# A change to a kernel

A Trainium2 kernel in Tile. Each change is traced through the code before it is run; then its result is given, and at the end why.

## The inputs

The reference program's inputs, by name, type and shape:

~~~text
L0_attn_x: float32 [16, 512, 128]
L0_attn_Wq: float32 [128, 128]
L0_attn_Wk: float32 [128, 32]
L0_attn_Wv: float32 [128, 32]
L0_attn_Wo: float32 [128, 128]
L0_ffn_Win: float32 [128, 64]
L0_ffn_bin_: float32 [64]
L0_ffn_W1: float32 [64, 16]
L0_ffn_b1: float32 [64, 16]
L0_ffn_W2: float32 [64, 16]
L0_ffn_b2: float32 [64]
L0_ffn_Wout: float32 [64, 128]
L0_ffn_bout: float32 [128]
L1_attn_W_toP: float32 [128, 64]
L1_attn_W_U: float32 [128, 64, 4]
L1_attn_W_F: float32 [128, 64]
L1_attn_W_V: float32 [64, 4]
L1_attn_W_lam: float32 [64, 64]
L1_attn_B_mat: float32 [64, 64]
L1_attn_C_mat: float32 [64, 64]
L1_attn_W_fromP: float32 [64, 128]
L1_ffn_gate_w: float32 [8, 128]
L1_ffn_w1: float32 [8, 128, 512]
L1_ffn_w2: float32 [8, 512, 128]
~~~

## The kernel

This version passes the check below.

~~~python
from contextlib import ExitStack
import concourse.bass as bass
import concourse.tile as tile
from concourse import mybir
from concourse.masks import make_causal_mask, make_identity
from concourse._compat import with_exitstack
F32 = mybir.dt.float32
U32 = mybir.dt.uint32
BF16 = mybir.dt.bfloat16
AF = mybir.ActivationFunctionType
ALU = mybir.AluOpType
AX = mybir.AxisListType
P = 128
S = 512
NT = S // P
D = 128
M = 64
HALF = 8
HD = 8
NR = 4
NG = 4
NH = NR * NG
NQP = 10
MXR = 96
E = 8
F = 512
NF = F // P
CAP = 128
EPS = 1e-5
NEG = -1.0e30
@with_exitstack
def tile_macaron(
    ctx: ExitStack,
    tc: tile.TileContext,
    x_in, wq_in, wk_in, wv_in, wo_in,
    win_in, bin_in, kw1_in, kb1_in, kw2_in, kb2_in, wout_in, bout_in,
    wtop_in, wu_in, wf_in, wvv_in, wlam_in, bmat_in, cmat_in, wfrom_in,
    gate_in, mw1_in, mw2_in,
    rope_in, rows_in,
    out,
):
    nc = tc.nc
    B = x_in.shape[0]
    PSUM = bass.MemoryType.PSUM
    const = ctx.enter_context(tc.tile_pool(name="const", bufs=1))
    x = []
    for b in range(B):
        xt = const.tile([P, NT, D], F32, name=f"x{b}")
        nc.sync.dma_start(out=xt, in_=x_in[b].rearrange("(c p) d -> p c d", p=P))
        x.append(xt)
    xnd = [tc.dram_tile([S, D], F32, name=f"xnd{b}") for b in range(B)]
    ident = const.tile([P, P], F32, name="ident")
    make_identity(nc, ident)
    mhalf = const.tile([P, NT], F32, name="mhalf")
    nc.gpsimd.memset(mhalf, -0.5)
    gate_sb = const.tile([E, D], F32, name="gate_sb")
    nc.scalar.dma_start(out=gate_sb, in_=gate_in)
    gateT = const.tile([D, E], F32, name="gateT")
    scores = const.tile([P, NT, B, E], F32, name="scores")
    probs = const.tile([P, NT, B * E], F32, name="probs")
    tokT = const.tile([CAP, B * E], F32, name="tokT")
    tokI = const.tile([CAP, B * E], U32, name="tokI")
    gainT = const.tile([CAP, B * E], F32, name="gainT")
    def layernorm(small, xt, dst):
        st = small.tile([P, NT, 6], F32, name="ln_st")
        mv = small.tile([P, NT, 2], F32, name="ln_mv")
        for c in range(NT):
            nc.vector.bn_stats(out=st[:, c, :], in_=xt[:, c, :])
        for c in range(NT):
            nc.vector.bn_aggr(out=mv[:, c, :], in_=st[:, c, :])
        ve = small.tile([P, NT], F32, name="ln_ve")
        nc.vector.tensor_scalar_add(ve, mv[:, :, 1], EPS)
        rstd = small.tile([P, NT], F32, name="ln_rstd")
        nc.gpsimd.tensor_tensor(rstd, ve, mhalf, ALU.pow)
        for c in range(NT):
            nc.vector.tensor_scalar(
                dst[:, c, :], xt[:, c, :], mv[:, c, 0:1], rstd[:, c : c + 1],
                ALU.subtract, ALU.mult,
            )
    def transposed(psum, tag, src, dst, copy):
        ps = psum.tile([P, NT, P], F32, name="ps_t", tag=tag)
        for c in range(NT):
            nc.tensor.transpose(ps[:, c, :], src[:, c, :], ident)
        copy(dst, ps.rearrange("p c q -> p (c q)"))
    def gate_scores(psum, tag, xnT, b):
        ps = psum.tile([P, NT, E], F32, name="ps_g", tag=tag)
        for c in range(NT):
            nc.tensor.matmul(ps[:, c, :], lhsT=xnT[:, bass.ts(c, P)], rhs=gateT, start=True, stop=True)
        nc.vector.tensor_copy(scores[:, :, b, :], ps)
    with ExitStack() as ph:
        cst = ph.enter_context(tc.tile_pool(name="p1_const", bufs=1))
        small = ph.enter_context(tc.tile_pool(name="p1_small", bufs=4))
        w2p = ph.enter_context(tc.tile_pool(name="p1_w2", bufs=2))
        w1p = ph.enter_context(tc.tile_pool(name="p1_w1", bufs=1))
        hp = ph.enter_context(tc.tile_pool(name="p1_h", bufs=4))
        ptp = ph.enter_context(tc.tile_pool(name="p1_pt", bufs=2))
        mm = ph.enter_context(tc.tile_pool(name="p1_mm", bufs=2, space=PSUM))
        kap = ph.enter_context(tc.tile_pool(name="p1_ka", bufs=1, space=PSUM))
        scp = ph.enter_context(tc.tile_pool(name="p1_sc", bufs=5, space=PSUM))
        win = cst.tile([D, 2, M], F32, name="win")
        binc = cst.tile([P, 1], F32, name="binc")
        kw1 = cst.tile([P, HALF], F32, name="kw1")
        kb1 = cst.tile([P, HALF], F32, name="kb1")
        kw2 = cst.tile([P, HALF], F32, name="kw2")
        for a in range(2):
            rows = slice(a * M, (a + 1) * M)
            cols = slice(a * HALF, (a + 1) * HALF)
            nc.scalar.dma_start(out=win[:, a, :], in_=win_in)
            nc.scalar.dma_start(out=binc[rows, :], in_=bin_in.unsqueeze(1))
            nc.scalar.dma_start(out=kw1[rows, :], in_=kw1_in[:, cols])
            nc.scalar.dma_start(out=kb1[rows, :], in_=kb1_in[:, cols])
            nc.scalar.dma_start(out=kw2[rows, :], in_=kw2_in[:, cols])
        kb2 = cst.tile([M, 1], F32, name="kb2")
        nc.scalar.dma_start(out=kb2, in_=kb2_in.unsqueeze(1))
        wout = cst.tile([P, D], F32, name="wout")
        for a in range(2):
            nc.scalar.dma_start(out=wout[a * M : (a + 1) * M, :], in_=wout_in)
        bout = cst.tile([1, D], F32, name="bout")
        nc.scalar.dma_start(out=bout, in_=bout_in.unsqueeze(0))
        rbias = cst.tile([P, HALF], F32, name="rbias")
        nc.vector.scalar_tensor_tensor(rbias, in0=kw1, scalar=binc, in1=kb1, op0=ALU.mult, op1=ALU.add)
        w2w = cst.tile([P, HALF, D], F32, name="w2w")
        for u in range(HALF):
            nc.vector.tensor_scalar(w2w[:, u, :], wout, kw2[:, u : u + 1], 0.5, ALU.mult, ALU.mult)
        ones = cst.tile([1, P], F32, name="ones1")
        nc.gpsimd.memset(ones, 1.0)
        kcr = cst.tile([1, D], F32, name="kcr")
        kcst = cst.tile([P, NT, D], F32, name="kcst")
        KR = NR * HD
        wq = cst.tile([D, NH, HD], F32, name="wq")
        nc.scalar.dma_start(out=wq, in_=wq_in.rearrange("k (h d) -> k h d", d=HD))
        wk = cst.tile([D, 2, NR, HD], F32, name="wk")
        nc.scalar.dma_start(out=wk[:, 0, :, :], in_=wk_in.rearrange("k (h d) -> k h d", d=HD))
        wv = cst.tile([D, KR], F32, name="wv")
        nc.scalar.dma_start(out=wv, in_=wv_in)
        wo = cst.tile([D, D], F32, name="wo")
        nc.scalar.dma_start(out=wo, in_=wo_in)
        rope = cst.tile([P, 2, S], F32, name="rope")
        nc.scalar.dma_start(out=rope, in_=rope_in)
        hh = HD // 2
        wqr = cst.tile([D, NH, HD], F32, name="wqr")
        nc.vector.tensor_copy(wqr[:, :, 0:hh], wq[:, :, hh:HD])
        nc.vector.tensor_copy(wqr[:, :, hh:HD], wq[:, :, 0:hh])
        nc.vector.tensor_copy(wk[:, 1, :, 0:hh], wk[:, 0, :, hh:HD])
        nc.vector.tensor_copy(wk[:, 1, :, hh:HD], wk[:, 0, :, 0:hh])
        identb = cst.tile([P, P], BF16, name="identb")
        make_identity(nc, identb)
        causal = cst.tile([P, P], BF16, name="causal")
        make_causal_mask(nc, causal, NEG)
        QP, KP = [], []
        for i in range(NQP):
            t = cst.tile([P, NG, S], BF16, name=f"qp{i}")
            nc.gpsimd.memset(t[MXR - 32 : MXR, :, :], 0.0)
            QP.append(t)
        for i in range(3):
            t = cst.tile([P, NR, S], BF16, name=f"kp{i}")
            nc.vector.memset(t[MXR - 32 : MXR, :, :], 0.0)
            nc.vector.memset(t[MXR : MXR + 3, :, :], 1.0)
            KP.append(t)
        ROWS = slice(0, MXR + 3)
        def packed(b):
            return [QP[(NR * b + r) % NQP] for r in range(NR)], KP[b % 3]
        psg = mm.tile([D, E], F32, name="ps_gate", tag="mm")
        nc.tensor.transpose(psg, gate_sb, ident[0:E, 0:E])
        nc.vector.tensor_copy(gateT, psg)
        psc = mm.tile([1, D], F32, name="ps_kc", tag="mm")
        nc.tensor.matmul(psc, lhsT=kb2, rhs=wout[0:M, :], start=True, stop=True)
        nc.vector.tensor_add(kcr, psc, bout)
        psc = mm.tile([P, D], F32, name="ps_kc2", tag="mm")
        nc.tensor.matmul(psc, lhsT=ones, rhs=kcr, start=True, stop=True)
        for c in range(NT):
            nc.vector.tensor_scalar_mul(kcst[:, c, :], psc, 0.5)
        def kan(b):
            xl = w2p.tile([P, NT, D], F32, name="kan_x")
            layernorm(small, x[b], xl)
            yield
            xT = w2p.tile([D, S], F32, name="kan_xT")
            transposed(mm, "mm", xl, xT, nc.scalar.copy)
            yield
            nc.gpsimd.tensor_tensor(x[b], x[b], kcst, ALU.add)
            ps = mm.tile([P, S], F32, name="ps_s", tag="mm")
            nc.tensor.matmul(ps, lhsT=win.rearrange("d a m -> d (a m)"), rhs=xT, start=True, stop=True)
            sk = w1p.tile([P, S], F32, name="kan_s")
            nc.vector.tensor_copy(sk, ps)
            yield
            po = kap.tile([P, NT, D], F32, name="ps_ko")
            for u in range(HALF):
                h = hp.tile([P, S], F32, name="kan_h")
                nc.scalar.activation(h, sk, AF.Relu, bias=rbias[:, u : u + 1], scale=kw1[:, u : u + 1])
                for c in range(NT):
                    nc.tensor.matmul(po[:, c, :], lhsT=h[:, bass.ts(c, P)], rhs=w2w[:, u, :],
                                     start=(u == 0 and c == 0), stop=(u == HALF - 1), skip_group_check=True)
                yield
            nc.vector.tensor_add(x[b], po, x[b])
            yield
        def parts(src, r, dst, copies):
            copies(dst[:, 0, :], src)
            nc.gpsimd.tensor_tensor(r, src, dst[:, 0, :], ALU.subtract)
            copies(dst[:, 1, :], r)
            nc.vector.tensor_tensor(dst[:, 2, :], r, dst[:, 1, :], ALU.subtract)
        def pack(to, scr, rows, first):
            for i in range(3):
                for j in range(3):
                    w = scr[i if first else j][rows]
                    k = (i * 3 + j) * HD
                    nc.sync.dma_start(out=to[k : k + HD, :, :], in_=w.rearrange("(h d) t -> d h t", d=HD))
        def attn_in(b, st):
            xl = w2p.tile([P, NT, D], F32, name="kan_x")
            layernorm(small, x[b], xl)
            yield
            xT = w2p.tile([D, S], F32, name="kan_xT")
            transposed(mm, "mm", xl, xT, nc.scalar.copy)
            yield
            pa = mm.tile([P, S], F32, name="ps_pa", tag="mm")
            nc.tensor.matmul(pa, lhsT=wq.rearrange("k h d -> k (h d)"), rhs=xT, start=True, stop=True)
            ta = w1p.tile([P, S], F32, name="rope_a")
            nc.vector.tensor_mul(ta, pa, rope[:, 0, :])
            pb = mm.tile([P, S], F32, name="ps_pb", tag="mm")
            nc.tensor.matmul(pb, lhsT=wqr.rearrange("k h d -> k (h d)"), rhs=xT, start=True, stop=True)
            tb = w1p.tile([P, S], F32, name="rope_b")
            nc.vector.tensor_mul(tb, pb, rope[:, 1, :])
            q = w1p.tile([P, S], F32, name="q")
            nc.gpsimd.tensor_tensor(q, ta, tb, ALU.add)
            yield
            pk = mm.tile([2 * KR, S], F32, name="ps_pk", tag="mm")
            nc.tensor.matmul(pk, lhsT=wk.rearrange("k w h d -> k (w h d)"), rhs=xT, start=True, stop=True)
            ka = w1p.tile([KR, S], F32, name="rope_ka")
            nc.vector.tensor_mul(ka, pk[0:KR, :], rope[0:KR, 0, :])
            kb = w1p.tile([KR, S], F32, name="rope_kb")
            nc.vector.tensor_mul(kb, pk[KR : 2 * KR, :], rope[KR : 2 * KR, 1, :])
            k = w1p.tile([KR, S], F32, name="k")
            nc.gpsimd.tensor_tensor(k, ka, kb, ALU.add)
            yield
            kpart = w1p.tile([KR, 3, S], BF16, name="kpart")
            parts(k, ka, kpart, nc.vector.tensor_copy)
            qp, kp = packed(b)
            scr = tc.dram_tile([3, KR, S], BF16, name=f"ks{b}")
            nc.sync.dma_start(out=scr.rearrange("i p t -> p i t"), in_=kpart)
            pack(kp, scr, slice(0, KR), False)
            yield
            qpart = w1p.tile([P, 3, S], BF16, name="qpart")
            parts(q, ta, qpart, nc.scalar.copy)
            scr = tc.dram_tile([3, P, S], BF16, name=f"qs{b}")
            nc.sync.dma_start(out=scr.rearrange("i p t -> p i t"), in_=qpart)
            yield
            for r in range(NR):
                while taken[0] < NR * b + r - NQP + 1:
                    yield
                pack(qp[r], scr, slice(32 * r, 32 * r + 32), True)
                yield
            pv = mm.tile([P, NT, KR], F32, name="ps_v", tag="mm")
            for c in range(NT):
                nc.tensor.matmul(pv[:, c, :], lhsT=xT[:, bass.ts(c, P)], rhs=wv, start=True, stop=True)
            va = w2p.tile([P, NT, NR, 32], F32, name="va")
            nc.gpsimd.memset(va[:, :, :, HD:32], 0.0)
            nc.gpsimd.memset(va[:, :, :, HD : HD + 1], 1.0)
            nc.vector.tensor_copy(va[:, :, :, 0:HD], pv.rearrange("p c (r d) -> p c r d", d=HD))
            st["va"] = va
            yield
        def stage_in(b, st):
            yield from kan(b)
            yield from attn_in(b, st)
        BANKS = [(3, (0,)), (3, (1,)), (3, (2,)), (3, (3,)), (2, (0,)), (2, (1,)), (2, (2,)), (2, (3,)),
                 (1, (0, 1)), (1, (2, 3)), (0, (0, 1, 2, 3))]
        def in_bank(ps, gs):
            return ps.rearrange("p (u w) -> p u w", w=S // len(gs))
        def maxima(b, st):
            qp, kp = packed(b)
            for half in range(2):
                mneg = w2p.tile([P, NT, NH // 2], F32, name="mneg")
                for r in (2 * half, 2 * half + 1):
                    for c, gs in BANKS:
                        n = (c + 1) * P
                        v = in_bank(scp.tile([P, S], F32, name="ps_sc", tag="sc"), gs)
                        nc.tensor.matmul(v[:, :, n - P : n], lhsT=identb,
                                         rhs=causal.unsqueeze(1).to_broadcast([P, len(gs), P]),
                                         start=True, stop=False, skip_group_check=True)
                        for u, g in enumerate(gs):
                            nc.tensor.matmul(v[:, u, 0:n], lhsT=qp[r][0 : 9 * HD, g, bass.ts(c, P)],
                                             rhs=kp[0 : 9 * HD, r, 0:n],
                                             start=False, stop=(u == len(gs) - 1), skip_group_check=True)
                        h = (r % 2) * NG + gs[0]
                        nc.vector.tensor_reduce(mneg[:, c, h : h + len(gs)], v[:, :, 0:n], AX.X, ALU.max, negate=True)
                        yield
                max_rows(b, half, mneg)
        def max_rows(b, half, mneg):
            H2 = NH // 2
            ms = w2p.tile([P, NT, 3, H2], BF16, name="ms")
            r = w2p.tile([P, NT, H2], F32, name="ms_r")
            nc.vector.tensor_copy(ms[:, :, 0, :], mneg)
            nc.vector.tensor_sub(r, mneg, ms[:, :, 0, :])
            nc.vector.tensor_copy(ms[:, :, 1, :], r)
            nc.vector.tensor_sub(ms[:, :, 2, :], r, ms[:, :, 1, :])
            pm = mm.tile([3 * H2, NT, P], BF16, name="ps_m", tag="mm")
            for c in range(NT):
                nc.tensor.transpose(pm[:, c, :], ms[:, c, :, :].rearrange("p i h -> p (i h)"), identb)
            mr = w2p.tile([3 * H2, S], BF16, name="mr")
            nc.vector.tensor_copy(mr, pm.rearrange("p c q -> p (c q)"))
            scr = tc.dram_tile([3, H2, S], BF16, name=f"ms{b}_{half}")
            nc.sync.dma_start(out=scr.rearrange("i h t -> (i h) t"), in_=mr)
            for k in range(2):
                nc.sync.dma_start(out=packed(b)[0][2 * half + k][MXR : MXR + 3, :, :],
                                  in_=scr[:, k * NG : (k + 1) * NG, :])
        OFF = [0, 512, 896, 1152]
        def weights(b, st):
            qp, kp = packed(b)
            st["pt"] = {}
            for r in range(NR):
                pt = ptp.tile([P, NG, 1280], F32, name="pt")
                st["pt"][r] = pt
                for c, gs in BANKS:
                    c = NT - 1 - c
                    n = S - c * P
                    v = in_bank(scp.tile([P, S], F32, name="ps_st", tag="sc"), gs)
                    for u, g in enumerate(gs):
                        nc.tensor.matmul(v[:, u, 0:n], lhsT=kp[ROWS, r, bass.ts(c, P)],
                                         rhs=qp[r][ROWS, g, c * P : S], start=True, stop=True)
                    o = pt[:, gs[0] : gs[0] + len(gs), OFF[c] : OFF[c] + n]
                    nc.scalar.activation(o, v[:, :, 0:n], AF.Exp, scale=HD ** -0.5)
                    dg = o[:, :, 0:P]
                    nc.gpsimd.affine_select(out=dg, in_=dg, compare_op=ALU.is_ge, fill=0.0, base=0,
                                            pattern=[[0, len(gs)], [1, P]], channel_multiplier=-1)
                    if c == NT - 1:
                        taken[0] = NR * b + r + 1
                    yield
        def outputs(b, st, r):
            pt, va, y = st["pt"].pop(r), st["va"], st["y"]
            po = mm.tile([P, S], F32, name="ps_av", tag="mm")
            for c in range(NT):
                n = S - c * P
                for g in range(NG):
                    nc.tensor.matmul(po[32 * g : 32 * g + 32, c * P : S], lhsT=va[:, c, r, :],
                                     rhs=pt[:, g, OFF[c] : OFF[c] + n], start=(c == 0), stop=(c == NT - 1))
                yield
            oT = w1p.tile([P, NT, P], F32, name="oT")
            nc.scalar.copy(oT.rearrange("p c q -> p (c q)"), po)
            pq = mm.tile([P, NT, NG, 32], F32, name="ps_oq", tag="mm")
            for c in range(NT):
                nc.tensor.transpose(pq[:, c, :, :].rearrange("p r w -> p (r w)"), oT[:, c, :], ident)
            rd = small.tile([P, NT, NG, 1], F32, name="rden")
            nc.vector.reciprocal(rd, pq[:, :, :, HD : HD + 1])
            nc.vector.tensor_mul(y[:, :, r, :, :], pq[:, :, :, 0:HD], rd.to_broadcast([P, NT, NG, HD]))
            yield
        def stage_out(b, st):
            yT = w1p.tile([P, S], F32, name="yT")
            transposed(mm, "mm", st["y"].rearrange("p c r g d -> p c (r g d)"), yT, nc.scalar.copy)
            yield
            po = mm.tile([P, NT, D], F32, name="ps_o", tag="mm")
            for c in range(NT):
                nc.tensor.matmul(po[:, c, :], lhsT=yT[:, bass.ts(c, P)], rhs=wo, start=True, stop=True)
            nc.vector.tensor_add(x[b], po, x[b])
            yield
            yield from kan(b)
            xn = w2p.tile([P, NT, D], F32, name="kan_x")
            layernorm(small, x[b], xn)
            nc.sync.dma_start(out=xnd[b].rearrange("(c p) d -> p c d", p=P), in_=xn)
            yield
            xT = w2p.tile([D, S], F32, name="kan_xT")
            transposed(mm, "mm", xn, xT, nc.scalar.copy)
            gate_scores(mm, "mm", xT, b)
            yield
        def step(g):
            return g is not None and next(g, g) is not g
        def run(g):
            while step(g):
                pass
        def sides(b):
            if b + 2 < B:
                yield from stage_in(b + 2, sts[b + 2])
            if b > 0:
                yield from stage_out(b - 1, sts[b - 1])
        taken = [0]
        sts = [dict() for _ in range(B)]
        run(stage_in(0, sts[0]))
        run(maxima(0, sts[0]))
        run(stage_in(1, sts[1]))
        for b in range(B):
            sts[b]["y"] = w2p.tile([P, NT, NR, NG, HD], F32, name="y")
            wts = weights(b, sts[b])
            mxs = maxima(b + 1, sts[b + 1]) if b + 1 < B else None
            side = sides(b)
            av = None
            for r in range(NR):
                for _ in BANKS:
                    step(wts)
                    step(mxs)
                    step(av)
                    step(side)
                run(av)
                av = outputs(b, sts[b], r)
            run(mxs)
            run(av)
            run(side)
        run(stage_out(B - 1, sts[B - 1]))
    wexp = ctx.enter_context(tc.tile_pool(name="wexp", bufs=1))
    mw1 = wexp.tile([D, E, F], F32, name="mw1")
    mw2 = wexp.tile([P, E, NF, D], F32, name="mw2")
    for e in range(E):
        nc.scalar.dma_start(out=mw1[:, e, :], in_=mw1_in[e])
        nc.sync.dma_start(out=mw2[:, e, :, :], in_=mw2_in[e].rearrange("(c p) d -> p c d", p=P))
    def experts(last):
        with ExitStack() as ph:
            cst = ph.enter_context(tc.tile_pool(name="moe_const", bufs=1))
            gp = ph.enter_context(tc.tile_pool(name="moe_g", bufs=3))
            wp = ph.enter_context(tc.tile_pool(name="moe_w", bufs=2))
            hp = ph.enter_context(tc.tile_pool(name="moe_h", bufs=3))
            mm = ph.enter_context(tc.tile_pool(name="moe_mm", bufs=2, space=PSUM))
            php = ph.enter_context(tc.tile_pool(name="moe_ph", bufs=2, space=PSUM))
            pyp = ph.enter_context(tc.tile_pool(name="moe_py", bufs=2, space=PSUM))
            pacc = ph.enter_context(tc.tile_pool(name="moe_acc", bufs=2, space=PSUM))
            iota = cst.tile([P, S], F32, name="iota")
            nc.gpsimd.iota(iota, pattern=[[1, S]], base=0, channel_multiplier=0,
                           allow_small_or_imprecise_dtypes=True)
            mx = cst.tile([P, NT * B], F32, name="mx")
            sc3 = scores.rearrange("p c b e -> p (c b) e")
            pr3 = probs.rearrange("p c (b e) -> p (c b) e", e=E)
            nc.vector.tensor_reduce(mx, sc3, AX.X, ALU.max)
            nc.vector.tensor_sub(pr3, sc3, mx.unsqueeze(2).to_broadcast([P, NT * B, E]))
            nc.scalar.activation(pr3, pr3, AF.Exp)
            sm = cst.tile([P, NT * B], F32, name="sm")
            nc.vector.tensor_reduce(sm, pr3, AX.X, ALU.add)
            rs = cst.tile([P, NT * B], F32, name="rs")
            nc.vector.reciprocal(rs, sm)
            nc.vector.tensor_mul(pr3, pr3, rs.unsqueeze(2).to_broadcast([P, NT * B, E]))
            wk = cst.tile([P, S], F32, name="wk")
            transposed(mm, "mm", probs, wk, nc.vector.tensor_copy)
            gain = cst.tile([P, CAP], F32, name="gain")
            tok = cst.tile([P, CAP], U32, name="tok")
            for i in range(CAP // 8):
                m8 = gain[:, bass.ts(i, 8)]
                nc.vector.max(out=m8, in_=wk)
                nc.vector.max_index(tok[:, bass.ts(i, 8)], m8, wk)
                nc.vector.match_replace(out=wk, in_to_replace=m8, in_values=wk, imm_value=-1.0)
            tokf = cst.tile([P, CAP], F32, name="tokf")
            nc.vector.tensor_copy(tokf, tok)
            ps = mm.tile([P, 2, P], F32, name="ps_r", tag="mm")
            nc.tensor.transpose(ps[:, 0, :], tokf, ident)
            nc.tensor.transpose(ps[:, 1, :], gain, ident)
            nc.vector.tensor_copy(tokT, ps[:, 0, :])
            nc.vector.tensor_copy(tokI, ps[:, 0, :])
            nc.vector.tensor_scalar_mul(gainT, ps[:, 1, :], 0.5)
            def fetch(b):
                xg = gp.tile([CAP, E, D], F32, name="xg")
                for e in range(E):
                    n = b * E + e
                    nc.gpsimd.indirect_dma_start(
                        out=xg[:, e, :], out_offset=None, in_=xnd[b],
                        in_offset=bass.IndirectOffsetOnAxis(ap=tokI[:, n : n + 1], axis=0),
                    )
                return xg
            def dispatch(b, xg):
                xinT = wp.tile([D, E, CAP], F32, name="xinT")
                for half in range(2):
                    copy = nc.vector.tensor_copy if half else nc.scalar.copy
                    sl = slice(half * 4, half * 4 + 4)
                    transposed(mm, "mm", xg[:, sl, :], xinT[:, sl, :].rearrange("d e j -> d (e j)"), copy)
                return xinT
            def mlp(b, xinT):
                acc = pacc.tile([P, NT, D], F32, name="acc")
                hs, ys = {}, {}
                for step in range(E + 2):
                    if step < E:
                        e = step
                        pst = php.tile([P, NF, CAP], F32, name="ps_h")
                        for f in range(NF):
                            nc.tensor.matmul(pst[:, f, :], lhsT=mw1[:, e, bass.ts(f, P)],
                                             rhs=xinT[:, e, :], start=True, stop=True)
                        h = hp.tile([P, NF, CAP], F32, name="h")
                        nc.scalar.activation(h, pst, AF.Gelu)
                        hs[e] = h
                    if 1 <= step <= E:
                        e = step - 1
                        n = b * E + e
                        sel = hp.tile([CAP, S], F32, name="sel")
                        nc.vector.tensor_scalar(sel, iota, tokT[:, n : n + 1], None, ALU.is_equal)
                        h = hs.pop(e)
                        py = pyp.tile([CAP, D], F32, name="ps_y")
                        for f in range(NF):
                            nc.tensor.matmul(py, lhsT=h[:, f, :], rhs=mw2[:, e, f, :],
                                             start=(f == 0), stop=(f == NF - 1))
                        ye = hp.tile([CAP, D], F32, name="ye")
                        nc.vector.tensor_scalar_mul(ye, py, gainT[:, n : n + 1])
                        ys[e] = ye, sel
                    if step >= 2:
                        e = step - 2
                        ye, sel = ys.pop(e)
                        for c in range(NT):
                            nc.tensor.matmul(acc[:, c, :], lhsT=sel[:, bass.ts(c, P)], rhs=ye,
                                             start=(e == 0 and c == 0), stop=(e == E - 1),
                                             skip_group_check=True)
                nc.vector.tensor_add(x[b], acc, x[b])
                if last:
                    nc.sync.dma_start(out=out[b].rearrange("(c p) d -> p c d", p=P), in_=x[b])
            xgs = [fetch(0), fetch(1)]
            ready = dispatch(0, xgs.pop(0))
            for b in range(B):
                now = ready
                if b + 2 < B:
                    xgs.append(fetch(b + 2))
                if b + 1 < B:
                    ready = dispatch(b + 1, xgs.pop(0))
                mlp(b, now)
    experts(last=False)
    with ExitStack() as ph:
        cst = ph.enter_context(tc.tile_pool(name="ssm_const", bufs=1))
        small = ph.enter_context(tc.tile_pool(name="ssm_small", bufs=4))
        wp = ph.enter_context(tc.tile_pool(name="ssm_w", bufs=3))
        mm = ph.enter_context(tc.tile_pool(name="ssm_mm", bufs=8, space=PSUM))
        wu = cst.tile([D, M, 4], F32, name="wu")
        nc.scalar.dma_start(out=wu, in_=wu_in)
        wvb = cst.tile([D, M, 4], F32, name="wvb")
        nc.sync.dma_start(out=wvb.rearrange("p m a -> p (m a)"),
                          in_=wvv_in.rearrange("m a -> (m a)").partition_broadcast(P))
        weff = cst.tile([D, M], F32, name="weff")
        nc.scalar.dma_start(out=weff, in_=wtop_in)
        wf = cst.tile([D, M], F32, name="wf")
        nc.scalar.dma_start(out=wf, in_=wf_in)
        blocks = []
        for name, src in (("wlam", wlam_in), ("bmat", bmat_in), ("cmat", cmat_in)):
            t = cst.tile([P, P], F32, name=name)
            nc.gpsimd.memset(t, 0.0)
            for a in range(2):
                nc.sync.dma_start(out=t[a * M : (a + 1) * M, a * M : (a + 1) * M], in_=src)
            blocks.append(t)
        wlam, bmat, cmat = blocks
        wfrom = cst.tile([P, D], F32, name="wfrom")
        for a in range(2):
            nc.scalar.dma_start(out=wfrom[a * M : (a + 1) * M, :], in_=wfrom_in)
        nc.vector.tensor_mul(wu, wu, wvb)
        ws = cst.tile([D, M], F32, name="ws")
        nc.vector.tensor_reduce(ws, wu, AX.X, ALU.add)
        nc.vector.tensor_add(weff, weff, ws)
        for pair in range(B // 2):
            pt = mm.tile([P, S], F32, name="ps_t2", tag="mm")
            pf = mm.tile([P, S], F32, name="ps_f", tag="mm")
            for a in range(2):
                b = 2 * pair + a
                xl = wp.tile([P, NT, D], F32, name="xl")
                layernorm(small, x[b], xl)
                xT = wp.tile([D, S], F32, name="xT")
                transposed(mm, "mm", xl, xT, nc.scalar.copy)
                rows = slice(a * M, (a + 1) * M)
                nc.tensor.matmul(pt[rows, :], lhsT=weff, rhs=xT, start=True, stop=True)
                nc.tensor.matmul(pf[rows, :], lhsT=wf, rhs=xT, start=True, stop=True)
            t = wp.tile([P, S], F32, name="t")
            nc.vector.tensor_copy(t, pt)
            fg = wp.tile([P, S], F32, name="fg")
            nc.scalar.activation(fg, pf, AF.Sigmoid)
            pl = mm.tile([P, S], F32, name="ps_l", tag="mm")
            nc.tensor.matmul(pl, lhsT=wlam, rhs=fg, start=True, stop=True)
            lam = wp.tile([P, S], F32, name="lam")
            nc.scalar.activation(lam, pl, AF.Sigmoid)
            pu = mm.tile([P, S], F32, name="ps_u", tag="mm")
            nc.tensor.matmul(pu, lhsT=bmat, rhs=t, start=True, stop=True)
            s = wp.tile([P, S], F32, name="s")
            nc.vector.tensor_tensor_scan(s, lam, pu, 0.0, ALU.mult, ALU.add)
            pc = mm.tile([P, S], F32, name="ps_c2", tag="mm")
            nc.tensor.matmul(pc, lhsT=cmat, rhs=s, start=True, stop=True)
            tt = wp.tile([P, S], F32, name="tt")
            nc.vector.tensor_add(tt, pc, t)
            for a in range(2):
                b = 2 * pair + a
                rows = slice(a * M, (a + 1) * M)
                po = mm.tile([P, NT, D], F32, name="ps_h2", tag="mm")
                for c in range(NT):
                    nc.tensor.matmul(po[:, c, :], lhsT=tt[rows, bass.ts(c, P)], rhs=wfrom[rows, :],
                                     start=True, stop=True)
                nc.vector.tensor_add(x[b], po, x[b])
                xn = wp.tile([P, NT, D], F32, name="xl")
                layernorm(small, x[b], xn)
                nc.sync.dma_start(out=xnd[b].rearrange("(c p) d -> p c d", p=P), in_=xn)
                xT = wp.tile([D, S], F32, name="xT")
                transposed(mm, "mm", xn, xT, nc.scalar.copy)
                gate_scores(mm, "mm", xT, b)
    experts(last=True)
_INS = [
    "L0_attn_x", "L0_attn_Wq", "L0_attn_Wk", "L0_attn_Wv", "L0_attn_Wo",
    "L0_ffn_Win", "L0_ffn_bin_", "L0_ffn_W1", "L0_ffn_b1", "L0_ffn_W2", "L0_ffn_b2",
    "L0_ffn_Wout", "L0_ffn_bout",
    "L1_attn_W_toP", "L1_attn_W_U", "L1_attn_W_F", "L1_attn_W_V", "L1_attn_W_lam",
    "L1_attn_B_mat", "L1_attn_C_mat", "L1_attn_W_fromP",
    "L1_ffn_gate_w", "L1_ffn_w1", "L1_ffn_w2",
]
_OUTS = [((16, 512, 128), "float32")]
def _constants():
    import numpy as np
    f = np.float32
    half = HD // 2
    inv = (f(1.0) / np.power(f(10000.0), np.arange(half, dtype=f) / f(half))).astype(f)
    fr = (np.arange(S, dtype=f)[None, :] * inv[:, None]).astype(f)
    cos, sin = np.cos(fr).astype(f), np.sin(fr).astype(f)
    d = np.arange(P) % HD
    rope = np.stack([cos[d % half], np.where((d < half)[:, None], -sin[d % half], sin[d % half])], axis=1)
    w = np.arange(P) % 32
    rows = np.stack(
        [w // 8 == g for g in range(NG)] + [w < 16, w == 16, w >= 16, w == 0], axis=1
    )
    return {"rope": np.ascontiguousarray(rope, dtype=f), "rows": np.ascontiguousarray(rows.astype(f))}
def kernel(**inputs):
    import numpy as _np
    import concourse.bacc as _bacc
    import concourse.tile as _tile
    from concourse import mybir as _mybir
    from concourse.bass_utils import run_bass_kernel_spmd as _run
    nc = _bacc.Bacc("TRN2", target_bir_lowering=False, num_devices=1)
    given = {name: _np.ascontiguousarray(inputs[name]) for name in _INS}
    given.update(_constants())
    arrays, args = {}, []
    for name, a in given.items():
        arrays[f"in_{name}_dram"] = a
        args.append(nc.dram_tensor(f"in_{name}_dram", a.shape, _mybir.dt.from_np(a.dtype), kind="ExternalInput").ap())
    for i, (shape, dtype) in enumerate(_OUTS):
        dt = _mybir.dt.from_np(_np.dtype(dtype))
        args.append(nc.dram_tensor(f"out_{i}_dram", shape, dt, kind="ExternalOutput").ap())
    with _tile.TileContext(nc) as tc:
        tile_macaron(tc, *args)
    r = _run(nc, [arrays], core_ids=[0])
    got = tuple(r.results[0][f"out_{i}_dram"] for i in range(len(_OUTS)))
    return got[0]
~~~

## The check

Each version is built for the chip and then run in the instruction-level simulator with its race detector on. The run must end, and the outputs must be finite and agree with the reference within bounds. A version can fail by a data race, a semaphore race, a deadlock, NaN or inf, wrong values, a read of memory that it has not written, or a refusal by the build. The simulator fills memory that was never written with NaN and refuses most reads of bytes that still belong to an earlier tile. Tile gives a tile its slot at its first write; tiles of one tag take their slots in the order in which the code first writes them, while other ready work may be reordered; a deadlock over slots is found when the kernel is built.

## Change 1, to the kernel above

~~~diff
--- before.py
+++ after.py
@@ -92,11 +92,14 @@
         small = ph.enter_context(tc.tile_pool(name="p1_small", bufs=4))
         w2p = ph.enter_context(tc.tile_pool(name="p1_w2", bufs=2))
         w1p = ph.enter_context(tc.tile_pool(name="p1_w1", bufs=1))
+        vap = ph.enter_context(tc.tile_pool(name="p1_va", bufs=3))
         hp = ph.enter_context(tc.tile_pool(name="p1_h", bufs=4))
         ptp = ph.enter_context(tc.tile_pool(name="p1_pt", bufs=2))
         mm = ph.enter_context(tc.tile_pool(name="p1_mm", bufs=2, space=PSUM))
+        avp = ph.enter_context(tc.tile_pool(name="p1_av", bufs=1, space=PSUM))
         kap = ph.enter_context(tc.tile_pool(name="p1_ka", bufs=1, space=PSUM))
-        scp = ph.enter_context(tc.tile_pool(name="p1_sc", bufs=5, space=PSUM))
+        scp = ph.enter_context(tc.tile_pool(name="p1_sc", bufs=2, space=PSUM))
+        stp = ph.enter_context(tc.tile_pool(name="p1_st", bufs=2, space=PSUM))
         win = cst.tile([D, 2, M], F32, name="win")
         binc = cst.tile([P, 1], F32, name="binc")
         kw1 = cst.tile([P, HALF], F32, name="kw1")
@@ -170,23 +173,50 @@
         nc.tensor.matmul(psc, lhsT=ones, rhs=kcr, start=True, stop=True)
         for c in range(NT):
             nc.vector.tensor_scalar_mul(kcst[:, c, :], psc, 0.5)
+        def norm(xt):
+            st = small.tile([P, NT, 6], F32, name="ln_st")
+            mv = small.tile([P, NT, 2], F32, name="ln_mv")
+            for c in range(NT):
+                nc.vector.bn_stats(out=st[:, c, :], in_=xt[:, c, :])
+            yield
+            for c in range(NT):
+                nc.vector.bn_aggr(out=mv[:, c, :], in_=st[:, c, :])
+            rstd = small.tile([P, NT], F32, name="ln_rstd")
+            nc.vector.tensor_scalar_add(rstd, mv[:, :, 1], EPS)
+            nc.gpsimd.tensor_tensor(rstd, rstd, mhalf, ALU.pow)
+            yield
+            yield
+            xl = w2p.tile([P, NT, D], F32, name="kan_x")
+            for c in range(NT):
+                nc.vector.tensor_scalar(xl[:, c, :], xt[:, c, :], mv[:, c, 0:1], rstd[:, c : c + 1],
+                                        ALU.subtract, ALU.mult)
+            yield
+            yield
+            xT = yield from turned(xl, "kan_xT", w2p)
+            return xl, xT
+        def turned(src, name, pool):
+            ps = mm.tile([P, NT, P], F32, name="ps_t", tag="mm")
+            for c in range(NT):
+                nc.tensor.transpose(ps[:, c, :], src[:, c, :], ident)
+            yield
+            dst = pool.tile([P, S], F32, name=name)
+            nc.scalar.copy(dst, ps.rearrange("p c q -> p (c q)"))
+            yield
+            return dst
         def kan(b):
-            xl = w2p.tile([P, NT, D], F32, name="kan_x")
-            layernorm(small, x[b], xl)
-            yield
-            xT = w2p.tile([D, S], F32, name="kan_xT")
-            transposed(mm, "mm", xl, xT, nc.scalar.copy)
-            yield
+            _, xT = yield from norm(x[b])
             nc.gpsimd.tensor_tensor(x[b], x[b], kcst, ALU.add)
             ps = mm.tile([P, S], F32, name="ps_s", tag="mm")
             nc.tensor.matmul(ps, lhsT=win.rearrange("d a m -> d (a m)"), rhs=xT, start=True, stop=True)
-            sk = w1p.tile([P, S], F32, name="kan_s")
-            nc.vector.tensor_copy(sk, ps)
+            yield
+            sk = w2p.tile([P, S], F32, name="kan_s")
+            nc.scalar.copy(sk, ps)
             yield
             po = kap.tile([P, NT, D], F32, name="ps_ko")
             for u in range(HALF):
                 h = hp.tile([P, S], F32, name="kan_h")
                 nc.scalar.activation(h, sk, AF.Relu, bias=rbias[:, u : u + 1], scale=kw1[:, u : u + 1])
+                yield
                 for c in range(NT):
                     nc.tensor.matmul(po[:, c, :], lhsT=h[:, bass.ts(c, P)], rhs=w2w[:, u, :],
                                      start=(u == 0 and c == 0), stop=(u == HALF - 1), skip_group_check=True)
@@ -195,9 +225,13 @@
             yield
         def parts(src, r, dst, copies):
             copies(dst[:, 0, :], src)
+            yield
             nc.gpsimd.tensor_tensor(r, src, dst[:, 0, :], ALU.subtract)
+            yield
             copies(dst[:, 1, :], r)
-            nc.vector.tensor_tensor(dst[:, 2, :], r, dst[:, 1, :], ALU.subtract)
+            yield
+            nc.gpsimd.tensor_tensor(dst[:, 2, :], r, dst[:, 1, :], ALU.subtract)
+            yield
         def pack(to, scr, rows, first):
             for i in range(3):
                 for j in range(3):
@@ -205,57 +239,57 @@
                     k = (i * 3 + j) * HD
                     nc.sync.dma_start(out=to[k : k + HD, :, :], in_=w.rearrange("(h d) t -> d h t", d=HD))
         def attn_in(b, st):
-            xl = w2p.tile([P, NT, D], F32, name="kan_x")
-            layernorm(small, x[b], xl)
-            yield
-            xT = w2p.tile([D, S], F32, name="kan_xT")
-            transposed(mm, "mm", xl, xT, nc.scalar.copy)
-            yield
+            _, xT = yield from norm(x[b])
+            pk = mm.tile([2 * KR, S], F32, name="ps_pk", tag="mm")
+            nc.tensor.matmul(pk, lhsT=wk.rearrange("k w h d -> k (w h d)"), rhs=xT, start=True, stop=True)
+            yield
+            ka = w1p.tile([KR, S], F32, name="rope_ka")
+            nc.vector.tensor_mul(ka, pk[0:KR, :], rope[0:KR, 0, :])
+            kb = w1p.tile([KR, S], F32, name="rope_kb")
+            nc.vector.tensor_mul(kb, pk[KR : 2 * KR, :], rope[KR : 2 * KR, 1, :])
             pa = mm.tile([P, S], F32, name="ps_pa", tag="mm")
             nc.tensor.matmul(pa, lhsT=wq.rearrange("k h d -> k (h d)"), rhs=xT, start=True, stop=True)
+            yield
+            k = w1p.tile([KR, S], F32, name="k")
+            nc.gpsimd.tensor_tensor(k, ka, kb, ALU.add)
             ta = w1p.tile([P, S], F32, name="rope_a")
             nc.vector.tensor_mul(ta, pa, rope[:, 0, :])
             pb = mm.tile([P, S], F32, name="ps_pb", tag="mm")
             nc.tensor.matmul(pb, lhsT=wqr.rearrange("k h d -> k (h d)"), rhs=xT, start=True, stop=True)
+            yield
             tb = w1p.tile([P, S], F32, name="rope_b")
             nc.vector.tensor_mul(tb, pb, rope[:, 1, :])
+            pv = mm.tile([P, NT, KR], F32, name="ps_v", tag="mm")
+            for c in range(NT):
+                nc.tensor.matmul(pv[:, c, :], lhsT=xT[:, bass.ts(c, P)], rhs=wv, start=True, stop=True)
+            yield
             q = w1p.tile([P, S], F32, name="q")
             nc.gpsimd.tensor_tensor(q, ta, tb, ALU.add)
-            yield
-            pk = mm.tile([2 * KR, S], F32, name="ps_pk", tag="mm")
-            nc.tensor.matmul(pk, lhsT=wk.rearrange("k w h d -> k (w h d)"), rhs=xT, start=True, stop=True)
-            ka = w1p.tile([KR, S], F32, name="rope_ka")
-            nc.vector.tensor_mul(ka, pk[0:KR, :], rope[0:KR, 0, :])
-            kb = w1p.tile([KR, S], F32, name="rope_kb")
-            nc.vector.tensor_mul(kb, pk[KR : 2 * KR, :], rope[KR : 2 * KR, 1, :])
-            k = w1p.tile([KR, S], F32, name="k")
-            nc.gpsimd.tensor_tensor(k, ka, kb, ALU.add)
-            yield
             kpart = w1p.tile([KR, 3, S], BF16, name="kpart")
-            parts(k, ka, kpart, nc.vector.tensor_copy)
+            kp_steps = parts(k, ka, kpart, nc.gpsimd.tensor_copy)
+            step(kp_steps)
+            va = vap.tile([P, NT, NR, 32], F32, name="va")
+            nc.gpsimd.memset(va[:, :, :, HD:32], 0.0)
+            nc.gpsimd.memset(va[:, :, :, HD : HD + 1], 1.0)
+            nc.vector.tensor_copy(va[:, :, :, 0:HD], pv.rearrange("p c (r d) -> p c r d", d=HD))
+            st["va"] = va
+            yield
+            qpart = w1p.tile([P, 3, S], BF16, name="qpart")
+            qp_steps = parts(q, ta, qpart, nc.scalar.copy)
+            while step(qp_steps):
+                step(kp_steps)
+                yield
+            run(kp_steps)
             qp, kp = packed(b)
             scr = tc.dram_tile([3, KR, S], BF16, name=f"ks{b}")
             nc.sync.dma_start(out=scr.rearrange("i p t -> p i t"), in_=kpart)
             pack(kp, scr, slice(0, KR), False)
-            yield
-            qpart = w1p.tile([P, 3, S], BF16, name="qpart")
-            parts(q, ta, qpart, nc.scalar.copy)
             scr = tc.dram_tile([3, P, S], BF16, name=f"qs{b}")
             nc.sync.dma_start(out=scr.rearrange("i p t -> p i t"), in_=qpart)
-            yield
             for r in range(NR):
                 while taken[0] < NR * b + r - NQP + 1:
                     yield
                 pack(qp[r], scr, slice(32 * r, 32 * r + 32), True)
-                yield
-            pv = mm.tile([P, NT, KR], F32, name="ps_v", tag="mm")
-            for c in range(NT):
-                nc.tensor.matmul(pv[:, c, :], lhsT=xT[:, bass.ts(c, P)], rhs=wv, start=True, stop=True)
-            va = w2p.tile([P, NT, NR, 32], F32, name="va")
-            nc.gpsimd.memset(va[:, :, :, HD:32], 0.0)
-            nc.gpsimd.memset(va[:, :, :, HD : HD + 1], 1.0)
-            nc.vector.tensor_copy(va[:, :, :, 0:HD], pv.rearrange("p c (r d) -> p c r d", d=HD))
-            st["va"] = va
             yield
         def stage_in(b, st):
             yield from kan(b)
@@ -271,7 +305,7 @@
                 for r in (2 * half, 2 * half + 1):
                     for c, gs in BANKS:
                         n = (c + 1) * P
-                        v = in_bank(scp.tile([P, S], F32, name="ps_sc", tag="sc"), gs)
+                        v = in_bank(scp.tile([P, S], F32, name="ps_sc"), gs)
                         nc.tensor.matmul(v[:, :, n - P : n], lhsT=identb,
                                          rhs=causal.unsqueeze(1).to_broadcast([P, len(gs), P]),
                                          start=True, stop=False, skip_group_check=True)
@@ -311,7 +345,7 @@
                 for c, gs in BANKS:
                     c = NT - 1 - c
                     n = S - c * P
-                    v = in_bank(scp.tile([P, S], F32, name="ps_st", tag="sc"), gs)
+                    v = in_bank(stp.tile([P, S], F32, name="ps_st"), gs)
                     for u, g in enumerate(gs):
                         nc.tensor.matmul(v[:, u, 0:n], lhsT=kp[ROWS, r, bass.ts(c, P)],
                                          rhs=qp[r][ROWS, g, c * P : S], start=True, stop=True)
@@ -325,73 +359,82 @@
                     yield
         def outputs(b, st, r):
             pt, va, y = st["pt"].pop(r), st["va"], st["y"]
-            po = mm.tile([P, S], F32, name="ps_av", tag="mm")
+            yield
+            yield
+            po = avp.tile([P, S], F32, name="ps_av")
             for c in range(NT):
                 n = S - c * P
                 for g in range(NG):
                     nc.tensor.matmul(po[32 * g : 32 * g + 32, c * P : S], lhsT=va[:, c, r, :],
                                      rhs=pt[:, g, OFF[c] : OFF[c] + n], start=(c == 0), stop=(c == NT - 1))
                 yield
-            oT = w1p.tile([P, NT, P], F32, name="oT")
+            oT = w2p.tile([P, NT, P], F32, name="oT")
             nc.scalar.copy(oT.rearrange("p c q -> p (c q)"), po)
+            yield
             pq = mm.tile([P, NT, NG, 32], F32, name="ps_oq", tag="mm")
             for c in range(NT):
                 nc.tensor.transpose(pq[:, c, :, :].rearrange("p r w -> p (r w)"), oT[:, c, :], ident)
+            yield
             rd = small.tile([P, NT, NG, 1], F32, name="rden")
             nc.vector.reciprocal(rd, pq[:, :, :, HD : HD + 1])
             nc.vector.tensor_mul(y[:, :, r, :, :], pq[:, :, :, 0:HD], rd.to_broadcast([P, NT, NG, HD]))
             yield
         def stage_out(b, st):
-            yT = w1p.tile([P, S], F32, name="yT")
-            transposed(mm, "mm", st["y"].rearrange("p c r g d -> p c (r g d)"), yT, nc.scalar.copy)
-            yield
+            yT = yield from turned(st["y"].rearrange("p c r g d -> p c (r g d)"), "yT", w1p)
             po = mm.tile([P, NT, D], F32, name="ps_o", tag="mm")
             for c in range(NT):
                 nc.tensor.matmul(po[:, c, :], lhsT=yT[:, bass.ts(c, P)], rhs=wo, start=True, stop=True)
+            yield
             nc.vector.tensor_add(x[b], po, x[b])
             yield
             yield from kan(b)
-            xn = w2p.tile([P, NT, D], F32, name="kan_x")
-            layernorm(small, x[b], xn)
+            xn, xT = yield from norm(x[b])
             nc.sync.dma_start(out=xnd[b].rearrange("(c p) d -> p c d", p=P), in_=xn)
-            yield
-            xT = w2p.tile([D, S], F32, name="kan_xT")
-            transposed(mm, "mm", xn, xT, nc.scalar.copy)
-            gate_scores(mm, "mm", xT, b)
+            ps = mm.tile([P, NT, E], F32, name="ps_g", tag="mm")
+            for c in range(NT):
+                nc.tensor.matmul(ps[:, c, :], lhsT=xT[:, bass.ts(c, P)], rhs=gateT, start=True, stop=True)
+            yield
+            nc.vector.tensor_copy(scores[:, :, b, :], ps)
             yield
         def step(g):
             return g is not None and next(g, g) is not g
         def run(g):
             while step(g):
                 pass
-        def sides(b):
-            if b + 2 < B:
-                yield from stage_in(b + 2, sts[b + 2])
-            if b > 0:
-                yield from stage_out(b - 1, sts[b - 1])
+        ph.enter_context(tc.manual_schedule(engines={
+            mybir.EngineType.PE, mybir.EngineType.Activation, mybir.EngineType.DVE, mybir.EngineType.Pool}))
         taken = [0]
         sts = [dict() for _ in range(B)]
         run(stage_in(0, sts[0]))
         run(maxima(0, sts[0]))
         run(stage_in(1, sts[1]))
+        sides = []
+        def turn():
+            sides[:] = [g for g in sides if step(g)]
         for b in range(B):
             sts[b]["y"] = w2p.tile([P, NT, NR, NG, HD], F32, name="y")
             wts = weights(b, sts[b])
             mxs = maxima(b + 1, sts[b + 1]) if b + 1 < B else None
-            side = sides(b)
-            av = None
-            for r in range(NR):
-                for _ in BANKS:
-                    step(wts)
-                    step(mxs)
-                    step(av)
-                    step(side)
-                run(av)
-                av = outputs(b, sts[b], r)
+            if b + 2 < B:
+                sides.append(stage_in(b + 2, sts[b + 2]))
+                into = sides[-1]
+            for i in range(NR * len(BANKS)):
+                step(wts)
+                step(mxs)
+                if i % len(BANKS) == 0 and i:
+                    sides.append(outputs(b, sts[b], i // len(BANKS) - 1))
+                if i == 13 and b > 0:
+                    sides.append(stage_out(b - 1, sts[b - 1]))
+                turn()
             run(mxs)
-            run(av)
-            run(side)
-        run(stage_out(B - 1, sts[B - 1]))
+            sides.append(outputs(b, sts[b], NR - 1))
+            while b + 2 < B and into in sides:
+                turn()
+        while sides:
+            turn()
+        sides.append(stage_out(B - 1, sts[B - 1]))
+        while sides:
+            turn()
     wexp = ctx.enter_context(tc.tile_pool(name="wexp", bufs=1))
     mw1 = wexp.tile([D, E, F], F32, name="mw1")
     mw2 = wexp.tile([P, E, NF, D], F32, name="mw2")
~~~

### Trace

**Step 1. The hunks in order.**
- Pools: `p1_va` (SBUF, 3) and `p1_av` (PSUM, 1) are new. `p1_sc` shrinks from 5 to 2, and `p1_st` (PSUM, 2) is new.
- `norm` and `turned` replace `layernorm` and `transposed` in this phase, with yields between producer and consumer. `ln_ve` goes.
- `kan`: `kan_s` moves to `w2p`, its copy moves to ScalarE, and each `h` gets a yield.
- `parts` becomes a generator, and its last subtract moves to GpSimd.
- `attn_in`: order is now pk, pa, pb, pv; `va` comes from `vap`; packing comes last.
- `maxima` and `weights` have separate PSUM tags.
- `outputs`: two idle steps, `ps_av` in `avp`, `oT` in `w2p`. `stage_out` is split into more steps.
- Driver: `manual_schedule` on PE, Activation, DVE and Pool; the list `sides` is advanced by `turn()`.

**Step 2. PSUM space.** mm 2 + av 1 + ka 1 + sc 2 + st 2 = 8 banks. Each tile is at most 2 KiB, so this is exactly eight banks.

**Step 3. SBUF bytes per partition.**
- `const`: x is 32768 and the rest is 6720, giving 39488.
- `p1_const`: small tiles 15424, QP 10×4096, KP 3×4096, giving 68672.
- `small`: about 896.
- `w2p`: 2×(3×2048 + 128 + 192 + 128 + 1024 + 2048 + 2048) = 23424.
- `w1p`: 6×2048 + 2×3072 + 2048 = 20480.
- `vap` 6144, `hp` 8192, `ptp` 2×20480 = 40960.

The sum is 208256. The Trainium skill's SBUF page gives about 208 KiB usable, so about 4,600 bytes remain.

**Step 4. What fixed order demands.** With four engines in program order, a cycle can arise if a tile's first write precedes, in program order, the last access of the tile whose slot it needs. The question for every tag is whether that happens. Let step n of a generator be the code up to its n-th yield.

**Step 5. `ps_ko`, one slot, two kans.** `norm` and `turned` take steps 1-7, ps_s step 8, sk step 9. The first activation is step 10, the first matmul step 11, the last matmul step 25, the add step 26. `stage_in` starts at i=0, so it holds the bank for i=10..25. `stage_out` starts at i=13. Its own four steps are i=13..16, and its kan step k falls at i=16+k, so its first matmul is i=27 and its add i=42. The hold ends at 25 before 27 begins, and 42 is inside the block. The next `stage_in` needs the bank at i=10 of the next block.

**Step 6. `mm`, two slots, up to three side generators.** Intervals of write to read:
- `stage_in`: 5-6, 7-8, 31-32, then pk 33-34, pa 34-35, pb 35-36, pv 36-37. In each shared step the old tile is read before the new one is written.
- `outputs` r=0,1,2 start at 11, 22, 33; `ps_oq` is written at step 8 and read at step 9: 18-19, 29-30, 40-41.
- `stage_out`: 13-14, 15-16, 22-23, 24-25. Its final norm starts at i=43, so in the next block ps_t is 4-5 and ps_g 6-7.
- `outputs` r=3, appended after i=43, writes at 7 and reads at 8 in the next block.

The crowded place is the start of a block, with list order `stage_out`, `outputs`, `stage_in`. At i=5 ps_t is read, then `stage_in` writes. At i=6 ps_g is written (two live), then `stage_in` reads. At i=7 ps_g is read, then ps_oq and ps_s are written: two live. At i=8 both are read. Three are never live.
`max_rows` writes and reads `ps_m` inside one step, at i=22 before `turn()` and in `run(mxs)` after i=43. No other mm tile is live at either point.

**Step 7. Does `while ... into in sides` disturb this?** `stage_in` reaches pv's read at step 38. Steps 39-42 are the four `qp_steps`, step 43 packs and yields, and step 44 (i=43) ends it. The loop is therefore empty. `kp_steps` has run once at step 38 and four times at 39-42, which finishes it before the DMA of `kpart`; all three parts are written.

**Step 8. QP and KP reuse.** Packing head r of b+2 waits for `taken` of at least 4b+r-1. The old owner of slot (4(b+2)+r)%10 is head 4b+r-2. At i=42, three heads are done, `taken` = 4b+3, and r=3 needs 4b+2. Old reads are emitted before the overwriting DMAs. KP[(b+2)%3] belonged to b-1, whose weights ended a block earlier. `maxima(b+1)` reads rows packed at i=42 of the previous block.

**Step 9. `pt`, `va`, `y`, `ps_av`.** `pt` of r is last read at 11(r+1)+5; `pt` of r+2 is first written at 11(r+2). For r=3 the reads are i=2..5 of the next block, against a reuse at i=11. `va(b+2)` is written at i=37 and takes the slot of `va(b-1)`, last read at i=5. `y(b)` is first written at i=19; `y(b-2)` was read at i=13 of block b-1. `stage_out(b-1)` reads `y(b-1)` at i=13, after its last part at i=8. `ps_av` lasts steps 3 to 7, and starts are 11 apart. All hold.

**Step 10. Other rings.** `kan_s`: 8..23 and 25..40. `kan_xT`: 5-6 and 6-7 at the block start, 23-24, 32-36. `kan_x`: the carried `xn` is written at i=2 and its DMA emitted at i=6, while `stage_in` writes the second slot at i=3; the third use is at i=20. `yT` is read one step after it is written. `rope_ka` and `rope_a` serve as `r` in `parts` and finish before the next `attn_in`. `sc` and `st` tiles are each consumed within one step.

**Step 11. Operands and names.** GpSimd's new work, `tensor_copy` and the last subtract, touches SBUF only. `kan_s` is copied from PSUM by ScalarE, which may read it. The in-place `pow` on `rstd` is elementwise. `step`, `run` and `turned` are closures defined before first execution. The arithmetic is unchanged apart from the engine doing the bf16 rounding.

**Step 12. The ends.** Block 0 has no `stage_out`. At b=14 and 15 there is no `stage_in`, and `b + 2 < B` short-circuits. After b=15 `turn()` drains `stage_out(14)` and the last `outputs`, then `stage_out(15)` runs alone. Every x[b] gets its scores.

**Step 13. Weighing.** No fault was found. The riskiest access is the third user of `mm` at i=7. It is closed by `scores[:, :, b, :]` being copied from ps_g earlier in the same turn. What `manual_schedule` itself checks is not printed. The SBUF margin is thin but positive. The forecast is a pass.

Verdict before the run: it passes the check (chance of passing: 84 in 100).

### Result

The version passed the check. It also gave the right result on a Trainium2 chip.

## Why change 1 passed

A near version deadlocked:

~~~text
DeadlockException: Deadlock detected!
Tile va_1420 (needed by I-1423, InstTensorCopy from kernel.py::271) is waiting for a slot of tag 'va' (without tag= or offset=, a tile's tag is its name) of pool 'p1_w2' (bufs=2); all of that tag's slots are held by va_385, va_808.
Tile ps_sc_1459 (needed by I-1460, InstMatmult from kernel.py::306) is waiting for a slot of tag 'ps_sc' (without tag= or offset=, a tile's tag is its name) of pool 'p1_sc' (bufs=2); all of that tag's slots are held by ps_sc_1432, ps_sc_1447.
If the tiles on a line above must be live at the same time, raise bufs= for their tag or give some of them another tag.
  line 653, in kernel: with _tile.TileContext(nc) as tc:
~~~

From that version to this one:

~~~diff
--- before.py
+++ after.py
@@ -93,7 +93,10 @@
         w2p = ph.enter_context(tc.tile_pool(name="p1_w2", bufs=2))
         w1p = ph.enter_context(tc.tile_pool(name="p1_w1", bufs=1))
+        vap = ph.enter_context(tc.tile_pool(name="p1_va", bufs=3))
         hp = ph.enter_context(tc.tile_pool(name="p1_h", bufs=4))
         ptp = ph.enter_context(tc.tile_pool(name="p1_pt", bufs=2))
-        mm = ph.enter_context(tc.tile_pool(name="p1_mm", bufs=4, space=PSUM))
+        mm = ph.enter_context(tc.tile_pool(name="p1_mm", bufs=2, space=PSUM))
+        avp = ph.enter_context(tc.tile_pool(name="p1_av", bufs=1, space=PSUM))
+        kap = ph.enter_context(tc.tile_pool(name="p1_ka", bufs=1, space=PSUM))
         scp = ph.enter_context(tc.tile_pool(name="p1_sc", bufs=2, space=PSUM))
         stp = ph.enter_context(tc.tile_pool(name="p1_st", bufs=2, space=PSUM))
@@ -210,5 +213,5 @@
             nc.scalar.copy(sk, ps)
             yield
-            po = mm.tile([P, NT, D], F32, name="ps_ko", tag="mm")
+            po = kap.tile([P, NT, D], F32, name="ps_ko")
             for u in range(HALF):
                 h = hp.tile([P, S], F32, name="kan_h")
@@ -266,5 +269,5 @@
             kp_steps = parts(k, ka, kpart, nc.gpsimd.tensor_copy)
             step(kp_steps)
-            va = w2p.tile([P, NT, NR, 32], F32, name="va")
+            va = vap.tile([P, NT, NR, 32], F32, name="va")
             nc.gpsimd.memset(va[:, :, :, HD:32], 0.0)
             nc.gpsimd.memset(va[:, :, :, HD : HD + 1], 1.0)
@@ -359,5 +362,5 @@
             yield
             yield
-            po = mm.tile([P, S], F32, name="ps_av", tag="mm")
+            po = avp.tile([P, S], F32, name="ps_av")
             for c in range(NT):
                 n = S - c * P
@@ -428,4 +431,6 @@
             while b + 2 < B and into in sides:
                 turn()
+        while sides:
+            turn()
         sides.append(stage_out(B - 1, sts[B - 1]))
         while sides:
~~~

`va` could most easily have broken it. In block b, `stage_in(b + 2)` reaches `va = vap.tile(...)` at i=37. By then `va` of b has been read in full for heads 0 and 1 only: head 2 reads it at i=35 to 38, and `outputs(b, sts[b], NR - 1)` is appended after i=43 and reads it at i=2 to 5 of the next block. `va` of b+1 is written and not yet read. Three tiles are therefore live, and `vap` has `bufs=3`. The slot reused at i=37 belonged to b-1, whose last read was at i=5.

The near version kept `va` in `w2p` with two slots. Its message shows that: `va_1420` waits while `va_385` and `va_808` hold both, likely batches 2, 0 and 1. The waiting `InstTensorCopy` is on VectorE, so the `tensor_reduce` calls queued behind it likely cannot free `ps_sc_1432` and `ps_sc_1447`. `ps_sc_1459` then stops the matmuls, and the reads of batch 0's `va` lie further on in that order.

The deciding rule comes from the message and the code: with the engine order fixed, a ring needs a slot for every tile whose last reader is written after the new tile's first write and is held up behind it. The near version deadlocked in the build, so no chip run of it exists.

The trace in hindsight. The forecast was right. Step 9 decided it: "`va(b+2)` is written at i=37 and takes the slot of `va(b-1)`, last read at i=5" is the exact condition that the near version lacked. Recounted, the 208256 bytes, the eight banks, the `ps_ko` and `mm` intervals and the `taken` values agree with the code. Step 13 ranked the third user of `mm` as the riskiest access, while the near run points to `va`. The pass settles the open doubt there about `manual_schedule` for this kernel only: its checks refused nothing in this build, and the build also fitted the SBUF sum.

To carry over. When a change fixes engine order and overlaps stages of several batches, count for each pool tag the tiles whose last reader is written after the next tile's first write, including readers deferred into the next block, and compare that with `bufs`.
